# A change to a kernel

A Trainium2 kernel in Tile for eight cores. Each change is traced through the code before it is run; then its result is given, and at the end why.

## The inputs

From the reference program:

~~~python
kernel_name = 'mk_sandwich_d2_jaxref_r8_1e046e'
~~~

The reference program's inputs, by name, type and shape, before any split over the cores:

~~~text
L0_attn_x: bfloat16 [2, 512, 256]
L0_attn_wq: bfloat16 [256, 256]
L0_attn_wk: bfloat16 [64, 256]
L0_attn_wv: bfloat16 [64, 256]
L0_attn_wo: bfloat16 [256, 256]
L0_ffn_W1: bfloat16 [1024, 256]
L0_ffn_W2: bfloat16 [256, 1024]
L0_ffn_W3: bfloat16 [1024, 256]
L1_attn_Wk: bfloat16 [256, 256]
L1_attn_bk: bfloat16 [256]
L1_attn_Wv: bfloat16 [256, 256]
L1_attn_bv: bfloat16 [256]
L1_attn_Wr: bfloat16 [256, 256]
L1_attn_br: bfloat16 [256]
L1_attn_Wo: bfloat16 [256, 256]
L1_attn_bo: bfloat16 [256]
L1_attn_tmk: bfloat16 [256]
L1_attn_tmv: bfloat16 [256]
L1_attn_tmr: bfloat16 [256]
L1_attn_u: bfloat16 [256]
L1_attn_w: bfloat16 [256]
L1_ffn_gate_w: bfloat16 [256, 32]
L1_ffn_wg: bfloat16 [32, 256, 96]
L1_ffn_wu: bfloat16 [32, 256, 96]
L1_ffn_wd: bfloat16 [32, 96, 256]
L1_ffn_sg: bfloat16 [256, 704]
L1_ffn_su: bfloat16 [256, 704]
L1_ffn_sd: bfloat16 [704, 256]
L1_ffn_seg: bfloat16 [256, 1]
~~~

## The kernel

This version passes the check below. Parts that the changes do not touch are left out, as marked.

~~~python
import ml_dtypes
import numpy as np
from contextlib import ExitStack
import concourse.bass as bass
import concourse.tile as tile
from concourse import mybir
from concourse.masks import make_identity
F32 = mybir.dt.float32
BF = mybir.dt.bfloat16
I32 = mybir.dt.int32
F16 = mybir.dt.float16
ENG = mybir.EngineType
NF = 3776
ACT = mybir.ActivationFunctionType
ALU = mybir.AluOpType
AX = mybir.AxisListType
GROUPS = [list(range(8))]
EPS = 1e-5
def input_shard_spec():
    all8 = (("core_a", "core_b", "hbm"), None)
    spec = {n: all8 for n in ("L0_ffn_W1", "L0_ffn_W3", "L0_ffn_W2", "L1_attn_Wk", "L1_attn_Wv", "L1_attn_Wr", "L1_attn_Wo")}
    spec["L0_attn_x"] = ("core_a", None, None)
    return spec
def _hadamard(n):
    h = np.ones((1, 1), np.float32)
    while h.shape[0] < n:
        h = np.block([[h, h], [h, -h]])
    return h
def kernel(tc: tile.TileContext, ins: dict, outs: list) -> None:
    nc = tc.nc
    v, a, g, t, sy = nc.vector, nc.scalar, nc.gpsimd, nc.tensor, nc.sync
    out = outs[0]
    es = ExitStack()
    with es:
        es.enter_context(tc.manual_schedule(engines={ENG.PE, ENG.Activation, ENG.DVE, ENG.SP}))
        sb = es.enter_context(tc.sbuf_pool(name="sb", bufs=1))
        wk2 = es.enter_context(tc.sbuf_pool(name="wk2", bufs=2))
        ps = es.enter_context(tc.psum_pool(name="ps", bufs=1))
        def S(shape, dt=BF, name=None):
            return sb.tile(shape, dt, name=name)
        def PG(shape, dt=F32):
            return ps.tile(shape, dt, name="pg", tag="g", bufs=4)
        def PS2(shape, dt=F32):
            return ps.tile(shape, dt, name="ps2", tag="s", bufs=2)
        x_sb = S([128, 4, 256], BF, "x_sb")
        xv = ins["L0_attn_x"][0, :, :].rearrange("(n p) d -> p n d", p=128)
        for kb in (0, 2):
# ... lines 48 to 50 left out
        sy.dma_start(wkv_n[64:128, :], ins["L0_attn_wv"][:, :])
        def load_nat(name, nm, ob, eng=sy):
            tl = S([128, ob, ins[name].shape[1]], BF, nm)
            eng.dma_start(tl[:], ins[name][:, :].rearrange("(o p) i -> p o i", p=128))
            return tl
# ... lines 56 to 62 left out
        for i, nm in enumerate(("Wk", "Wv", "Wr", "Wo")):
            sy.dma_start(wt_n[:, i, :], ins["L1_attn_" + nm][:, :])
        had_d = nc.inline_tensor((_hadamard(128) / 32.0).astype(ml_dtypes.bfloat16))
        had = S([128, 128], BF, "had")
        sy.dma_start(had[:], had_d[:, :])
        cols = {}
        def load_col(nm):
            c = S([128, 2], BF, "c_" + nm)
            sy.dma_start(c[:], ins["L1_attn_" + nm][:].rearrange("(k p) -> p k", p=128))
            cols[nm] = c
        for nm in ("tmk", "tmv"):
            load_col(nm)
        wo_n = load_nat("L0_attn_wo", "wo_n", 2)
        bo_r = S([1, 256], BF, "bo_r")
        gw = S([128, 2, 33], BF, "gw")
        wgs = S([128, 32, 2, 96], BF, "wgs")
# ... lines 79 to 81 left out
        wds = S([128, 30, 256], BF, "wds")
        def load_exp(dst, nm):
            srcw = ins[nm][:, :, :].rearrange("e (p k) f -> p e (k f)", k=2)
            for q in range(4):
                sy.dma_start(dst[:, 8 * q:8 * q + 8, :, :].rearrange("p e k f -> p e (k f)"), srcw[:, 8 * q:8 * q + 8, :])
        load_exp(wgs, "L1_ffn_wg")
        def late_loads():
            for nm in ("tmr", "u", "w", "bk", "bv", "br"):
                load_col(nm)
            sy.dma_start(bo_r[:], ins["L1_attn_bo"][:].unsqueeze(0))
            sy.dma_start(gw[:, :, 0:32], ins["L1_ffn_gate_w"][:, :].rearrange("(p k) e -> p k e", k=2))
            sy.dma_start(gw[:, :, 32:33], ins["L1_ffn_seg"][:, :].rearrange("(p k) e -> p k e", k=2))
            sy.dma_start(sgs[:], ins["L1_ffn_sg"][:, :].rearrange("(p k) f -> p k f", k=2))
            sy.dma_start(sus[:], ins["L1_ffn_su"][:, :].rearrange("(p k) f -> p k f", k=2))
            load_exp(wus, "L1_ffn_wu")
            sdv, wdv = ins["L1_ffn_sd"], ins["L1_ffn_wd"][:, :, :].rearrange("e f d -> (e f) d")
            sy.dma_start(wds[:, 0:5, :], sdv[0:640, :].rearrange("(n p) d -> p n d", p=128))
            sy.dma_start(wds[0:64, 5, :], sdv[640:704, :])
            sy.dma_start(wds[64:128, 5, :], wdv[0:64, :])
            for n0, n1 in ((0, 8), (8, 16), (16, 23)):
                sy.dma_start(wds[:, 6 + n0:6 + n1, :],
                             wdv[64 + 128 * n0:64 + 128 * n1, :].rearrange("(n p) d -> p n d", p=128))
            sy.dma_start(wds[0:64, 29, :], wdv[3008:3072, :])
# ... lines 105 to 114 left out
        wqT = S([128, 2, 8, 128], BF, "wqT")
        g.memset(wqT[:, :, 4:8, :], 0.0)
        Pb = [S([128, 4, 8, 128], BF, f"P{i}") for i in range(2)]
        for P in Pb:
            for kb in range(1, 4):
                g.memset(P[:, kb, :, 0:32 * kb], 0.0)
        wkT = S([128, 2, 2, 128], BF, "wkT")
        V9 = S([128, 4, 8, 9], F16, "V9")
        onesf = S([128, 128], F32, "onesf")
        ones1 = S([1, 128], BF, "ones1")
        epst = S([128, 1], F32, "epst")
        sums = S([128, 4], F32, "sums")
        hr = S([128, 72], F16, "hr")
        C = S([128, 2, 40], F32, "C")
        v.memset(epst[:], EPS)
        hl = S([128, 2], F32, "hl")
        v.memset(hl[:], 0.0)
        v.memset(hl[0:64, 0:1], 1.0)
        v.memset(hl[64:128, 1:2], 1.0)
        v.memset(hr[:, 0:8], 0.0)
        v.memset(C[:], 0.0)
# ... lines 136 to 141 left out
        j = pid % 4
        b4 = (pid // 4) * 4
        isel = S([128, 160], F16, "isel")
        v.tensor_copy(isel[:, 0:128], ident[:])
        v.tensor_copy(isel[:, 128:160], ident[:, bass.ds(j * 32, 32)])
        id16 = isel[:, 0:128]
        def small(nm):
            return wk2.tile([128, 1], F32, name=nm)
        def rsq(var, eps, tag):
            l = small(tag + "l")
            r = small(tag + "r")
            a.activation(l[:], var, ACT.Ln, bias=eps)
            a.activation(r[:], l[:], ACT.Exp, scale=-0.5)
            return r
        def stats(src, tag):
            st = wk2.tile([128, 6], F32, name=tag + "st")
            mv = wk2.tile([128, 2], F32, name=tag + "mv")
            v.bn_stats(st[:], src)
            v.bn_aggr(mv[:], st[:])
            return mv
        def ln_pair(py, xc, vx, eps, tag, mid=None):
            mv = stats(py, tag)
            r = rsq(mv[:, 1:2], eps, tag + "a")
            junk = wk2.tile([128, 256], F32, name="junk")
            c2 = small(tag + "c2")
            v.scalar_tensor_tensor(junk[:], py, 2.0 / 256, xc, ALU.mult, ALU.mult, accum_out=c2[:])
            t1 = small(tag + "t1")
            v2 = S([128, 1], F32, tag + "v2")
            v.scalar_tensor_tensor(t1[:], mv[:, 1:2], r[:], c2[:], ALU.mult, ALU.add)
            v.scalar_tensor_tensor(v2[:], t1[:], r[:], vx, ALU.mult, ALU.add)
            r2 = rsq(v2[:], epst[:], tag + "b")
            tmp = wk2.tile([128, 256], F32, name="lntmp")
            v.scalar_tensor_tensor(tmp[:], py, r[:], xc, ALU.mult, ALU.add)
            mr = small(tag + "mr")
            v.tensor_tensor(mr[:], mv[:, 0:1], r[:], ALU.mult)
            xh = S([128, 256], F16, tag + "xh")
            v.tensor_scalar(xh[:], tmp[:], mr[:], r2[:], ALU.subtract, ALU.mult)
            xcn = S([128, 256], F32, tag + "xc")
            g.tensor_scalar(xcn[:], tmp[:], mr[:], None, ALU.subtract)
            return xh, xcn, v2
        def to_feature_major(src, dst, step=False, eng=None):
            p = PG([128, 2, 128], F16)
            for k in range(2):
                in_ = src[:, k:256:2] if step else src[:, k * 128:(k + 1) * 128]
                t.transpose(p[:, k, :], in_, id16)
            if eng is v:
                v.tensor_copy(dst, p[:])
            else:
                a.copy(dst, p[:])
        mv4 = S([128, 4, 2], F32, "mv4")
        xh = S([128, 4, 256], F16, "xh")
        xT = S([128, 2, 512], F16, "xT")
        xoT = S([128, 2, 128], F16, "xoT")
        wvT = S([128, 2, 64], BF, "wvT")
        Ksb = S([128, 2, 512], BF, "Ksb")
        Qsb = S([128, 2, 4, 128], BF, "Qsb")
        r4 = []
        pt = {}
        def st_kb(kb):
            st = wk2.tile([128, 6], F32, name="st0")
            v.bn_stats(st[:], x_sb[:, kb, :])
            v.bn_aggr(mv4[:, kb, :], st[:])
            r4.append(rsq(mv4[:, kb, 1:2], epst[:], f"r4{kb}"))
        def ap_kb(kb):
            v.tensor_scalar(xh[:, kb, :], x_sb[:, kb, :], mv4[:, kb, 0:1], r4[kb][:], ALU.subtract, ALU.mult)
        def tr_kb(kb):
            p = PG([128, 2, 160], F32)
            for k in range(2):
                t.matmul(p[:, k, :], lhsT=xh[:, kb, k * 128:(k + 1) * 128], rhs=isel[:], start=True, stop=True)
            pt[kb] = p
        def ev_o(kb):
            v.tensor_copy(xoT[:, :, kb * 32:(kb + 1) * 32], pt[kb][:, :, 128:160])
        def ev_x(kb):
            a.copy(xT[:, :, kb * 128:(kb + 1) * 128], pt[kb][:, :, 0:128])
        def k_proj(kb):
            p = PG([128, 2, 128], F32)
            for s in range(2):
                for k in range(2):
                    t.matmul(p[:, s, :], lhsT=wkT[:, k, s, :], rhs=xT[:, k, kb * 128:(kb + 1) * 128], start=(k == 0), stop=(k == 1))
            v.tensor_scalar(Ksb[:, :, kb * 128:(kb + 1) * 128], p[:], kb1[:], None, ALU.add)
        def q_proj(s, eng):
            p = PG([128, 4, 128], F32)
            for gg in range(4):
                for k in range(2):
                    t.matmul(p[:, gg, :], lhsT=wqT[:, k, 4 * s + gg, :], rhs=xoT[:, k, :], start=(k == 0), stop=(k == 1))
            if eng is v:
                v.tensor_copy(Qsb[:, s, :, :], p[:])
            else:
                a.copy(Qsb[:, s, :, :], p[:])
# ... lines 231 to 233 left out
        v.tensor_copy(mask[:], tri[:, bass.ds(j * 32, 32)])
        def wq_prep(s):
            p = PG([128, 2, 128], BF)
            for k in range(2):
                t.transpose(p[:, k, :], wq_n[:, s, k * 128:(k + 1) * 128], ident[:])
            for k in range(2):
                a.activation(wqT[:, k, 4 * s:4 * s + 4, :].rearrange("p g (r w) -> p r g w", w=32)[:, :, :, 0:8],
                             p[:, k, :].rearrange("p (r g d) -> p r g d", g=4, d=8), ACT.Sign)
        ajunk = S([128, 512], BF, "ajunk")
        st_kb(0)
        st_kb(1)
        ap_kb(0)
        tr_kb(0)
        st_kb(2)
        ap_kb(1)
        pkv = PG([128, 2, 128], BF)
        for k in range(2):
            t.transpose(pkv[:, k, :], wkv_n[:, k * 128:(k + 1) * 128], ident[:])
        a.activation(wkT[:].rearrange("p k s (r w) -> p k (s r) w", w=32)[:, :, :, 0:8],
                     pkv[:, :, 0:64].rearrange("p k (h d) -> p k h d", d=8), ACT.Sign)
        a.activation(ajunk[:, 0:256], wkv_n[:], ACT.Abs, accum_out=sums[:, 3:4])
        st_kb(3)
        ev_o(0)
        tr_kb(1)
        a.activation(wvT[:], pkv[:, :, 64:128], ACT.Sign)
        ap_kb(2)
        v.tensor_scalar(sums[:, 1:3], hl[:], sums[:, 3:4], None, ALU.mult)
        a.activation(ajunk[:], wq_n[:].rearrange("p o i -> p (o i)"), ACT.Abs, accum_out=sums[:, 0:1])
        wq_prep(0)
        ev_x(0)
        ap_kb(3)
        ev_o(1)
        tr_kb(2)
        ev_x(1)
        tr_kb(3)
        psm = PG([128, 4], F32)
        t.matmul(psm[:, 0:3], lhsT=onesf[:], rhs=sums[:, 0:3], start=True, stop=True)
        ev_o(2)
        ev_o(3)
        scl = S([128, 4], F32, "scl")
        v.tensor_scalar(scl[:, 1:3], psm[:, 1:3], 1.0 / 16384, EPS, ALU.mult, ALU.max)
        v.tensor_scalar(scl[:, 0:1], psm[:, 0:1], 1.0 / 65536, EPS, ALU.mult, ALU.max)
        esc = S([128, 1], F32, "esc")
        v.scalar_tensor_tensor(esc[:], scl[:, 0:1], float(1.0 / np.sqrt(8.0)), scl[:, 1:2], ALU.mult, ALU.mult)
        fi = S([1, 1], I32, "fi")
        v.tensor_scalar(fi[:], esc[0:1, :], float(60.0 / 524288), None, ALU.is_gt)
        ev_x(2)
        ev_x(3)
        k_proj(0)
        q_proj(0, a)
        for kb in range(1, 4):
            k_proj(kb)
        flag = nc.values_load(fi[0:1, 0:1], engines=[ENG.PE, ENG.DVE], min_val=0, max_val=1)
        wq_prep(1)
        q_proj(1, v)
        def v_proj():
            p = PG([128, 4, 64], F32)
            for kb in range(4):
                for k in range(2):
                    t.matmul(p[:, kb, :], lhsT=xT[:, k, kb * 128:(kb + 1) * 128], rhs=wvT[:, k, :], start=(k == 0), stop=(k == 1))
            v.tensor_copy(V9[:, :, :, 0:8], p[:].rearrange("p n (h d) -> p n h d", d=8))
# ... lines 295 to 298 left out
        chain = tc.alloc_semaphore("chain")
        with tc.If(flag > 0):
            with tc.tile_critical(sync_engine=ENG.DVE, name="rowmax"):
                n_ = [0]
                def seq(eng, ins_fn):
                    eng.wait_ge(chain, n_[0])
                    ins_fn().then_inc(chain, 1)
                    n_[0] += 1
# ... lines 307 to 332 left out
        def f_res():
            px = PG([128, 256], F32)
            for kb in range(4):
                t.matmul(px[32 * kb:32 * kb + 32, :], lhsT=isel[:, 128:160], rhs=x_sb[:, kb, :], start=True, stop=True,
                         tile_position=(0, 32 * kb))
            v.tensor_copy(xr0[:], px[:])
            st = wk2.tile([128, 6], F32, name="st0")
            v.bn_stats(st[:], xr0[:])
            v.bn_aggr(mv0[:], st[:])
            v.tensor_scalar(xc0[:], xr0[:], mv0[:, 0:1], None, ALU.subtract)
        def f_vo():
            v.tensor_reduce(sums[:, 3:4], wo_n[:].rearrange("p o i -> p (o i)"), axis=AX.X, op=ALU.add,
                            apply_absolute_value=True)
            p = PG([128, 1], F32)
            t.matmul(p[:], lhsT=onesf[:], rhs=sums[:, 3:4], start=True, stop=True)
            v.tensor_scalar(scl[:, 3:4], p[:], 1.0 / 65536, EPS, ALU.mult, ALU.max)
            vo = small("vo")
            v.tensor_tensor(vo[:], scl[:, 2:3], scl[:, 3:4], ALU.mult)
            v.tensor_tensor(vo[:], vo[:], vo[:], ALU.mult)
            v.reciprocal(vo[:], vo[:])
            v.tensor_scalar(epsa[:], vo[:], EPS, None, ALU.mult)
# ... lines 354 to 360 left out
        for i, nm in enumerate(("tmk", "tmv")):
            g.tensor_copy(tms[:, 2 * i, :], cols[nm][:])
            g.tensor_scalar(tms[:, 2 * i + 1, :], cols[nm][:], -1.0, 1.0, ALU.mult, ALU.add)
        def f_w2():
# ... lines 365 to 368 left out
            for i, d in enumerate((4, 2, 1)):
                cv = w2f[i][:].rearrange("p (x two d) f -> p x two d f", two=2, d=d)
                nv = w2f[i + 1][:].rearrange("p (x two d) f -> p x two d f", two=2, d=d)
                if d == 4:
                    A_, B_, C_, D_ = cv[:, 0, 0], cv[:, 0, 1], nv[:, 0, 0], nv[:, 0, 1]
                else:
                    A_, B_, C_, D_ = cv[:, :, 0], cv[:, :, 1], nv[:, :, 0], nv[:, :, 1]
                g.tensor_tensor(C_, A_, B_, ALU.add)
                g.tensor_tensor(D_, A_, B_, ALU.subtract)
        def f_w2h():
            p = PG([128, 256], F32)
            t.matmul(p[:], lhsT=had[:], rhs=w2f[3][:].rearrange("p a b -> p (a b)"), start=True, stop=True)
            v.tensor_copy(s2, p[:])
        def f_w13():
            p = PG([128, 2, 2, 128], BF)
            for w in range(2):
                for k in range(2):
                    t.transpose(p[:, w, k, :], w13_n[:, w, k * 128:(k + 1) * 128], ident[:])
            v.tensor_copy(s13, p[:])
        def f_wt():
            p = PG([128, 4, 2, 32], BF)
            for w in range(4):
                for k in range(2):
                    t.transpose(p[:, w, k, :], wt_n[:, w, k * 128:(k + 1) * 128], ident[0:32, 0:32])
            for w in range(2):
                v.tensor_tensor(s4[:, 2 * w:2 * w + 2], p[:, w].unsqueeze(1).to_broadcast([128, 2, 2, 32]),
                                tms[:, 2 * w:2 * w + 2, :].unsqueeze(3).to_broadcast([128, 2, 2, 32]), ALU.mult)
            v.tensor_copy(s4[:, 4:6], p[:, 2:4])
        cu = S([128, 2], F32, "cu")
        zc = S([128, 2], F32, "zc")
        n2w = S([128, 2], F32, "n2w")
# ... lines 400 to 402 left out
        tmr = S([128, 2], F32, "tmr")
        def consts():
            g.tensor_tensor(cu[:], cols["u"][:], cols["bk"][:], ALU.add)
            g.tensor_tensor(zc[:], cu[:], cols["w"][:], ALU.subtract)
            g.tensor_scalar(n2w[:], cols["w"][:], -2.0, None, ALU.mult)
            g.tensor_scalar(n64w[:], cols["w"][:], -64.0, None, ALU.mult)
            g.tensor_copy(bvf[:], cols["bv"][:])
            g.tensor_copy(brf[:], cols["br"][:])
            g.tensor_copy(tmr[:], cols["tmr"][:])
        def f_send():
            with tc.collective(replica_groups=GROUPS, shared_outs=[rcv[:]], sems=1) as cc:
                (rs,) = cc.sems
                inc = cc.remote_dma_broadcast_einops(rcv[:], snd[:], remote_sem=rs, repeat="R p f -> S p R f")
                cc.wait_inc(rs, inc, acquire=[rcv[:]])
            sy.dma_start(gate[:], rcv[0:1, 7, 1150:1152])
            late_loads()
            consts()
        gate = S([1, 2], BF, "gate")
        def W13(w, k, hb):
            return rcv[:, hb, (2 * w + k) * 128:(2 * w + k + 1) * 128]
        def W2P(hi):
            return rcv[:, :, 512 + 32 * hi:512 + 32 * hi + 32].bitcast(F16)
        wts = S([128, 10, 256], BF, "wts")
        def f_wts():
            g.tensor_copy(wts[:].rearrange("p i (r f) -> p r i f", r=8),
                          rcv[:, :, 768:1088].rearrange("p r (i f) -> p r i f", f=32))
        def WTl(i, k, h):
            return wts[:, 2 * i + k, h * 128:(h + 1) * 128]
        def WTr(i, k):
            o = 768 + (2 * i + k) * 32
            return rcv[:, :, o:o + 32]
        po = ps.tile([128, 32, 9], F32, name="po", tag="g", bufs=4)
# ... lines 435 to 437 left out
        def scores(n):
            gi, kb = items[n]
            s, rp = groups[gi]
            nq = 128 - 32 * kb
            pss = PS2([128, 2, 512], F32)
            for r2 in range(2):
                r = 2 * rp + r2
                t.matmul(pss[:, r2, 0:4 * nq].rearrange("p (g q) -> p g q", g=4),
                         lhsT=Ksb[32 * r:32 * r + 9, s, kb * 128:(kb + 1) * 128],
                         rhs=Qsb[32 * r:32 * r + 9, s, :, 32 * kb:128],
                         start=True, stop=True, tile_position=(32 * r, 0))
            sc_t[n] = pss
        def softexp(n):
            gi, kb = items[n]
            nq = 128 - 32 * kb
            P = Pb[gi % 2]
            a.activation(P[:, kb, :, 32 * kb:128].rearrange("p (r g) q -> p r g q", r=2),
                         sc_t[n][:, :, 0:4 * nq].rearrange("p r (g q) -> p r g q", g=4), ACT.Exp, scale=esc[:])
            ms = P[:, kb, :, 32 * kb:32 * kb + 32]
            v.tensor_tensor(ms, ms, mask[:].unsqueeze(1).to_broadcast([128, 8, 32]), ALU.mult)
        def av(gi, lo=0, hi_=8):
            s, rp = groups[gi]
            h0 = s * 16 + rp * 8
            P = Pb[gi % 2]
            for h in range(h0 + lo, h0 + hi_):
                for kb in range(4):
                    t.matmul(po[:, h, :], lhsT=P[:, kb, h - h0, :], rhs=V9[:, kb, h // 4, :], start=(kb == 0), stop=(kb == 3))
        fillers = {0: [v_proj, f_w2], 1: [f_w13], 2: [f_wt], 3: [f_w2h, f_send, f_wts], 9: [f_res], 11: [f_vo]}
        scores(0)
        scores(1)
        for n in range(16):
# ... lines 469 to 478 left out
        for k in range(2):
            for s in range(2):
                t.transpose(pwo[:, k, s * 128:(s + 1) * 128], wo_n[:, s, k * 128:(k + 1) * 128], ident[:])
        a.activation(woT[:], pwo[:], ACT.Sign)
        av(3)
        rec = S([128, 32], F32, "rec")
        v.reciprocal(rec[:], po[:, :, 8])
        at = S([128, 32, 8], F16, "at")
        v.tensor_tensor(at[:], po[:, :, 0:8], rec[:].unsqueeze(2).to_broadcast([128, 32, 8]), ALU.mult)
        atT = S([128, 2, 128], F16, "atT")
        to_feature_major(at[:].rearrange("p h d -> p (h d)"), atT[:])
        py = PG([128, 256], F32)
        for k in range(2):
            t.matmul(py[:], lhsT=atT[:, k, :], rhs=woT[:, k, :], start=(k == 0), stop=(k == 1))
        xh1, xc1, v1_ = ln_pair(py[:], xc0[:], mv0[:, 1:2], epsa[:], "n1")
        a.preload_act_table(ACT.Silu)
        xT1 = S([128, 2, 128], F16, "xT1")
        to_feature_major(xh1[:], xT1[:], eng=v)
        hT = S([128, 8, 128], BF, "hT")
        for half in range(2):
            p = PS2([128, 2, 4, 128], F32)
            for wi in range(2):
                for hb in range(4):
                    for k in range(2):
                        t.matmul(p[:, wi, hb, :], lhsT=W13(wi, k, 4 * half + hb), rhs=xT1[:, k, :], start=(k == 0), stop=(k == 1))
            sl = wk2.tile([128, 4, 128], F32, name="sl")
            a.activation(sl[:], p[:, 0], ACT.Silu)
            v.tensor_tensor(hT[:, 4 * half:4 * half + 4, :], sl[:], p[:, 1], ALU.mult)
        a.preload_act_table_set("natural_log_exp_and_others")
        py = PG([128, 256], F32)
        for hb in range(8):
            t.matmul(py[:], lhsT=hT[:, hb, :], rhs=W2P(hb), start=(hb == 0), stop=(hb == 7))
        hmask = S([128, 8], F32, "hmask")
        v.tensor_copy(hmask[:], hz[:, bass.ds(j * 8, 8)])
        xh2, xc2, v2_ = ln_pair(py[:], xc1[:], v1_[:], epst[:], "n2")
        XP = S([128, 2, 4, 33], F16, "XP")
# ... lines 515 to 526 left out
        slot = b4 + (j + 3) % 4
# ... lines 528 to 532 left out
        pk = PG([128, 2, 128], F32)
# ... lines 534 to 541 left out
        for (pp, wp) in ((pk, 0), (pv, 2)):
            for h in range(2):
                o_ = pp[:, h, :].rearrange("p (m r) -> p m r", r=32)
                for k in range(2):
                    t.matmul(o_[:, :, 0], lhsT=WTl(wp + 1, k, h), rhs=hx[:, k, :], start=False, stop=(k == 1 and h == 1))
        dm = S([128, 2, 128], F32, "dm")
        ym = S([128, 2, 128], F32, "ym")
        D = S([128, 2, 2, 128], F32, "D")
        E1 = S([128, 2, 128], F32, "E1")
        for h in range(2):
            v.tensor_scalar(dm[:, h, :], pk[:, h, :], zc[:, h:h + 1], 0.0, ALU.add, ALU.min)
        a.activation(D[:, 1], dm[:], ACT.Exp)
        for h in range(2):
            v.tensor_scalar(ym[:, h, :], pk[:, h, :], zc[:, h:h + 1], 0.0, ALU.add, ALU.max)
            a.activation(E1[:, h, :], ym[:, h, :], ACT.Exp, scale=-1.0, bias=n2w[:, h:h + 1])
        ysum = S([128, 8], F32, "ysum")
        cs = S([128, 3, 8], F32, "cs")
        e1m = S([128, 8], F32, "e1m")
        E1v = E1[:].rearrange("p h (m r) -> p (h m) r", r=32)
        E1f = E1[:].rearrange("p h c -> p (h c)")
        for h in range(2):
            v.scalar_tensor_tensor(D[:, 0, h, :], pv[:, h, :], bvf[:, h:h + 1], D[:, 1, h, :], ALU.add, ALU.mult)
        v.tensor_tensor(e1m[:], E1v[:, :, 0], hmask[:], ALU.mult)
        v.memset(E1v[:, :, 0], 0.0)
        v.tensor_reduce(ysum[:], ym[:].rearrange("p h (m r) -> p (h m) r", r=32), axis=AX.X, op=ALU.add)
        for h in range(2):
            a.activation(cs[:, 2, 4 * h:4 * h + 4], ysum[:, 4 * h:4 * h + 4], ACT.Exp, scale=-1.0, bias=n64w[:, h:h + 1])
        A = S([128, 2, 256], F32, "A")
        for q in range(2):
            v.tensor_tensor_scan(A[:, q, :], E1f, D[:, q].rearrange("p h c -> p (h c)"), 0.0, ALU.mult, ALU.add)
        v.tensor_copy(cs[:, 0:2, :], A[:].rearrange("p q (n r) -> p q n r", r=32)[:, :, :, 31])
        cr = S([128, 8, 24], F32, "cr")
        with tc.collective(replica_groups=GROUPS, shared_outs=[cr[:]], sems=1) as cc:
            (rs,) = cc.sems
            inc = cc.remote_dma_broadcast_einops(cr[:], cs[:].rearrange("p q n -> p (q n)"), remote_sem=rs,
                                                 repeat="R p f -> S p R f")
            dx = S([128, 2, 4, 32], F16, "dx")
            v.tensor_tensor(dx[:], XP[:, :, :, 1:33], XP[:, :, :, 0:32], ALU.subtract)
            rin = S([128, 2, 4, 32], BF, "rin")
            for k in range(2):
                v.scalar_tensor_tensor(rin[:, k], dx[:, k], tmr[:, k:k + 1], XP[:, k, :, 0:32], ALU.mult, ALU.add)
            rf = rin[:].rearrange("p k m r -> p k (m r)")
            sg = S([128, 2, 128], F32, "sg")
            sgb = S([128, 2, 128], BF, "sgb")
            a.activation(sg[:], rf, ACT.Exp, scale=-1.0)
            a.activation(sg[:], sg[:], ACT.Ln, bias=onesf[:, 0:1])
            a.activation(sgb[:], sg[:], ACT.Exp, scale=-1.0)
            rsl = S([128, 2, 128], BF, "rsl")
# ... lines 590 to 595 left out
            for h in range(2):
                a.activation(rr[:, h, :], pr[:, h, :], ACT.Identity, bias=brf[:, h:h + 1])
            cc.wait_inc(rs, inc, acquire=[cr[:]])
        ct = S([128, 3, 8, 4], F32, "ct")
        for q in range(3):
            v.tensor_copy(ct[:, q], cr[:, bass.ds(b4, 4), 8 * q:8 * q + 8].rearrange("p j n -> p n j"))
        v.memset(ct[:, 2, 0:8:4, 0:1], 0.0)
        for q in range(2):
            v.tensor_tensor_scan(C[:, q, 1:33], ct[:, 2].rearrange("p n j -> p (n j)"),
                                 ct[:, q].rearrange("p n j -> p (n j)"), 0.0, ALU.mult, ALU.add)
        inj = S([128, 2, 8], F32, "inj")
        for q in range(2):
            v.tensor_tensor(inj[:, q], C[:, q, bass.ds(j, 32)].rearrange("p (n f) -> p n f", f=4)[:, :, 0], e1m[:], ALU.mult)
        Dv = D[:].rearrange("p q h (m r) -> p q (h m) r", r=32)[:, :, :, 0]
        v.tensor_tensor(Dv, Dv, inj[:], ALU.add)
        A2 = S([128, 2, 256], F32, "A2")
        rb = S([128, 256], F32, "rb")
# ... lines 613 to 619 left out
        v.tensor_tensor(wr[:].rearrange("p h c -> p (h c)"), ar[:], rb[:], ALU.mult)
        py = PG([128, 256], F32)
        t.matmul(py[:], lhsT=ones1[:], rhs=bo_r[:], start=True, stop=False)
        for h in range(2):
            t.matmul(py[:], lhsT=wr[:, h, :], rhs=WTr(5, h), start=False, stop=(h == 1))
        xh3, xc3, v3_ = ln_pair(py[:], xc2[:], v2_[:], epst[:], "n3")
        a.preload_act_table(ACT.Silu)
        xT3 = S([128, 2, 128], F16, "xT3")
        to_feature_major(xh3[:], xT3[:], step=True, eng=v)
        x3 = S([128, 256], F32, "x3")
        g.tensor_scalar(x3[:], xc3[:], mv0[:, 0:1], None, ALU.add)
        pg_ = PG([128, 33], F32)
        for k in range(2):
            t.matmul(pg_[:], lhsT=xT3[:, k, :], rhs=gw[:, k, :], start=(k == 0), stop=(k == 1))
        chunks = [("s", 0, 352), ("s", 352, 352)] + [("e", e, 96 * min(5, 32 - e)) for e in range(0, 32, 5)]
        offs = [0]
        for c_ in chunks:
            offs.append(offs[-1] + c_[2])
        pgus = {}
        def gate_up(ci):
            kind, o, w = chunks[ci]
            pgu = PS2([128, 2, 512], F32)
            for wi, (we, ws) in enumerate(((wgs, sgs), (wus, sus))):
                for k in range(2):
                    rhs = ws[:, k, o:o + w] if kind == "s" else we[:, o:o + w // 96, k, :]
                    t.matmul(pgu[:, wi, 0:w], lhsT=xT3[:, k, :], rhs=rhs, start=(k == 0), stop=(k == 1))
            pgus[ci] = pgu
        h_all = S([128, NF], BF, "h_all")
        def act_mul(ci):
            kind, o, w = chunks[ci]
            pgu = pgus[ci]
            s1 = wk2.tile([128, 480], F32, name="s1")
            a.activation(s1[:, 0:w], pgu[:, 0, 0:w], ACT.Silu)
            if kind == "s":
                v.scalar_tensor_tensor(h_all[:, offs[ci]:offs[ci] + w], pgu[:, 1, 0:w], sig[:], s1[:, 0:w], ALU.mult, ALU.mult)
            else:
                for i in range(w // 96):
                    v.scalar_tensor_tensor(h_all[:, offs[ci] + 96 * i:offs[ci] + 96 * i + 96], pgu[:, 1, 96 * i:96 * i + 96],
                                           cw[:, o + i:o + i + 1], s1[:, 96 * i:96 * i + 96], ALU.mult, ALU.mult)
        tgroups = [(b, min(4, 30 - b)) for b in range(0, 30, 4)]
        hTs = {}
        def trans(ti):
            b0, nb = tgroups[ti]
            p = PG([128, 4, 128], BF)
            hTm = wk2.tile([128, 4, 128], BF, name="hTm", bufs=3)
            for i in range(nb):
                m = min(128, NF - (b0 + i) * 128)
                t.transpose(p[0:m, i, :], h_all[:, (b0 + i) * 128:(b0 + i) * 128 + m], ident[:])
            full = nb if (b0 + nb) * 128 <= NF else nb - 1
            a.copy(hTm[:, 0:full], p[:, 0:full])
            if full < nb:
                a.copy(hTm[0:64, full], p[0:64, full])
            hTs[ti] = hTm
        pacc = PG([128, 256], F32)
        def down(ti):
            b0, nb = tgroups[ti]
            for i in range(nb):
                m = min(128, NF - (b0 + i) * 128)
                t.matmul(pacc[:], lhsT=hTs[ti][0:m, i, :], rhs=wds[0:m, b0 + i, :], start=(ti == 0 and i == 0),
                         stop=(ti == len(tgroups) - 1 and i == nb - 1))
# ... lines 680 to 684 left out
        nm = S([128, 1], F32, "nm")
        v.tensor_scalar(nm[:], m8[:, 0:1], -0.5, None, ALU.mult)
        th = S([128, 33], F32, "th")
        a.activation(th[:, 32:33], lg[:, 32:33], ACT.Tanh, scale=0.5)
        a.activation(th[:, 0:32], lg[:, 0:32], ACT.Tanh, scale=0.5, bias=nm[:])
        sig = S([128, 1], F32, "sig")
        v.tensor_scalar(sig[:], th[:, 32:33], 0.5, 0.5, ALU.mult, ALU.add)
        gate_up(1)
        act_mul(0)
        cd = S([128, 32], F32, "cd")
        v.tensor_scalar(cd[:], th[:, 0:32], -1.0, 1.0, ALU.mult, ALU.add)
        v.reciprocal(cd[:], cd[:])
        ce = S([128, 32], F32, "ce")
# ... lines 698 to 702 left out
        cw = S([128, 32], F32, "cw")
        v.tensor_scalar(cw[:], cm[:], csum[:], None, ALU.mult)
        nt = 0
        nd = 0
        for ci in range(1, len(chunks)):
            if ci + 1 < len(chunks):
                gate_up(ci + 1)
            act_mul(ci)
            while nd < nt:
                down(nd)
                nd += 1
            while nt < len(tgroups) and (tgroups[nt][0] + tgroups[nt][1]) * 128 <= offs[ci]:
                trans(nt)
                nt += 1
        while nd < nt:
            down(nd)
            nd += 1
        while nt < len(tgroups):
            trans(nt)
            nt += 1
        a.preload_act_table_set("natural_log_exp_and_others")
        while nd < nt:
            down(nd)
            nd += 1
        mv = stats(pacc[:], "n4")
        r = rsq(mv[:, 1:2], epst[:], "n4a")
        tmp = wk2.tile([128, 256], F32, name="lntmp")
# ... lines 730 to 734 left out
        og = S([128, 8, 256], BF, "og")
        with tc.collective(replica_groups=GROUPS, shared_outs=[og[:]], sems=1) as cc:
            (rs,) = cc.sems
            inc = cc.remote_dma_broadcast_einops(og[:], xo[:], remote_sem=rs, repeat="R p f -> S p R f")
            cc.wait_inc(rs, inc, acquire=[og[:]])
        for m in range(4):
            for bb in range(2):
                eng = sy if bb == 0 else a
                eng.dma_start(out[bb, 128 * m:128 * m + 128, :].rearrange("(jj r) d -> r jj d", r=32),
                              og[32 * m:32 * m + 32, 4 * bb:4 * bb + 4, :])
~~~

## The check

Each version is built for the chip and then run in the instruction-level simulator with its race detector on. The run must end, and the outputs must be finite and agree with the reference within bounds. A version can fail by a data race, a semaphore race, a deadlock, NaN or inf, wrong values, a read of memory that it has not written, or a refusal by the build. The simulator fills memory that was never written with NaN and refuses most reads of bytes that still belong to an earlier tile. Tile gives a tile its slot at its first write; tiles of one tag take their slots in the order in which the code first writes them, while other ready work may be reordered; a deadlock over slots is found when the kernel is built.

## Change 1, to the kernel above

~~~diff
--- before.py
+++ after.py
@@ -66,9 +66,9 @@
         had = S([128, 128], BF, "had")
         sy.dma_start(had[:], had_d[:, :])
         cols = {}
-        def load_col(nm):
+        def load_col(nm, eng=sy):
             c = S([128, 2], BF, "c_" + nm)
-            sy.dma_start(c[:], ins["L1_attn_" + nm][:].rearrange("(k p) -> p k", p=128))
+            eng.dma_start(c[:], ins["L1_attn_" + nm][:].rearrange("(k p) -> p k", p=128))
             cols[nm] = c
         for nm in ("tmk", "tmv"):
             load_col(nm)
@@ -85,12 +85,13 @@
             for q in range(4):
                 sy.dma_start(dst[:, 8 * q:8 * q + 8, :, :].rearrange("p e k f -> p e (k f)"), srcw[:, 8 * q:8 * q + 8, :])
         load_exp(wgs, "L1_ffn_wg")
+        def small_loads():
+            for nm in ("tmr", "u", "w", "bk", "bv", "br"):
+                load_col(nm, g)
+            g.dma_start(bo_r[:], ins["L1_attn_bo"][:].unsqueeze(0))
+            g.dma_start(gw[:, :, 0:32], ins["L1_ffn_gate_w"][:, :].rearrange("(p k) e -> p k e", k=2))
+            g.dma_start(gw[:, :, 32:33], ins["L1_ffn_seg"][:, :].rearrange("(p k) e -> p k e", k=2))
         def late_loads():
-            for nm in ("tmr", "u", "w", "bk", "bv", "br"):
-                load_col(nm)
-            sy.dma_start(bo_r[:], ins["L1_attn_bo"][:].unsqueeze(0))
-            sy.dma_start(gw[:, :, 0:32], ins["L1_ffn_gate_w"][:, :].rearrange("(p k) e -> p k e", k=2))
-            sy.dma_start(gw[:, :, 32:33], ins["L1_ffn_seg"][:, :].rearrange("(p k) e -> p k e", k=2))
             sy.dma_start(sgs[:], ins["L1_ffn_sg"][:, :].rearrange("(p k) f -> p k f", k=2))
             sy.dma_start(sus[:], ins["L1_ffn_su"][:, :].rearrange("(p k) f -> p k f", k=2))
             load_exp(wus, "L1_ffn_wu")
@@ -115,9 +116,6 @@
         wqT = S([128, 2, 8, 128], BF, "wqT")
         g.memset(wqT[:, :, 4:8, :], 0.0)
         Pb = [S([128, 4, 8, 128], BF, f"P{i}") for i in range(2)]
-        for P in Pb:
-            for kb in range(1, 4):
-                g.memset(P[:, kb, :, 0:32 * kb], 0.0)
         wkT = S([128, 2, 2, 128], BF, "wkT")
         V9 = S([128, 4, 8, 9], F16, "V9")
         onesf = S([128, 128], F32, "onesf")
@@ -126,6 +124,8 @@
         sums = S([128, 4], F32, "sums")
         hr = S([128, 72], F16, "hr")
         C = S([128, 2, 40], F32, "C")
+        zer = S([128, 512], BF, "zer")
+        v.memset(zer[:], 0.0)
         v.memset(epst[:], EPS)
         hl = S([128, 2], F32, "hl")
         v.memset(hl[:], 0.0)
@@ -145,6 +145,14 @@
         v.tensor_copy(isel[:, 0:128], ident[:])
         v.tensor_copy(isel[:, 128:160], ident[:, bass.ds(j * 32, 32)])
         id16 = isel[:, 0:128]
+        ajunk = S([128, 512], BF, "ajunk")
+        for P in Pb:
+            for kb in range(1, 4):
+                g.memset(P[:, kb, :, 0:32 * kb], 0.0)
+        def warm(n, cols_=512):
+            pw = PG([128, 512], F32)
+            for _ in range(n):
+                t.matmul(pw[:, 0:cols_], lhsT=zer[:, 0:128], rhs=zer[:, 0:cols_], start=True, stop=True)
         def small(nm):
             return wk2.tile([128, 1], F32, name=nm)
         def rsq(var, eps, tag):
@@ -197,15 +205,13 @@
         Qsb = S([128, 2, 4, 128], BF, "Qsb")
         r4 = []
         pt = {}
-        def st_kb(kb):
-            st = wk2.tile([128, 6], F32, name="st0")
-            v.bn_stats(st[:], x_sb[:, kb, :])
-            v.bn_aggr(mv4[:, kb, :], st[:])
-            r4.append(rsq(mv4[:, kb, 1:2], epst[:], f"r4{kb}"))
+        ptile = []
         def ap_kb(kb):
-            v.tensor_scalar(xh[:, kb, :], x_sb[:, kb, :], mv4[:, kb, 0:1], r4[kb][:], ALU.subtract, ALU.mult)
+            v.tensor_scalar(xh[:, kb, :], x_sb[:, kb, :], mv4[:, kb, 0:1], r4[kb], ALU.subtract, ALU.mult)
         def tr_kb(kb):
-            p = PG([128, 2, 160], F32)
+            if kb % 2 == 0:
+                ptile.append(PS2([128, 2, 512], F32))
+            p = ptile[-1][:, kb % 2, 0:320].rearrange("p (k f) -> p k f", k=2)
             for k in range(2):
                 t.matmul(p[:, k, :], lhsT=xh[:, kb, k * 128:(k + 1) * 128], rhs=isel[:], start=True, stop=True)
             pt[kb] = p
@@ -239,37 +245,54 @@
             for k in range(2):
                 a.activation(wqT[:, k, 4 * s:4 * s + 4, :].rearrange("p g (r w) -> p r g w", w=32)[:, :, :, 0:8],
                              p[:, k, :].rearrange("p (r g d) -> p r g d", g=4, d=8), ACT.Sign)
-        ajunk = S([128, 512], BF, "ajunk")
-        st_kb(0)
-        st_kb(1)
-        ap_kb(0)
-        tr_kb(0)
-        st_kb(2)
-        ap_kb(1)
+        def bn(kb):
+            st = wk2.tile([128, 6], F32, name="st4", bufs=4)
+            v.bn_stats(st[:], x_sb[:, kb, :])
+            return st
+        lr = S([128, 4], F32, "lr")
+        rs4 = S([128, 4], F32, "rs4")
+        def rsq2(k0):
+            a.activation(lr[:, k0:k0 + 2], mv4[:, k0:k0 + 2, 1], ACT.Ln, bias=epst[:])
+            a.activation(rs4[:, k0:k0 + 2], lr[:, k0:k0 + 2], ACT.Exp, scale=-0.5)
+        for kb in range(4):
+            r4.append(rs4[:, kb:kb + 1])
+        warm(8)
+        st0 = bn(0)
+        st1 = bn(1)
+        v.bn_aggr(mv4[:, 0, :], st0[:])
+        v.bn_aggr(mv4[:, 1, :], st1[:])
+        rsq2(0)
+        st2 = bn(2)
+        st3 = bn(3)
+        v.bn_aggr(mv4[:, 2, :], st2[:])
+        v.bn_aggr(mv4[:, 3, :], st3[:])
         pkv = PG([128, 2, 128], BF)
         for k in range(2):
             t.transpose(pkv[:, k, :], wkv_n[:, k * 128:(k + 1) * 128], ident[:])
         a.activation(wkT[:].rearrange("p k s (r w) -> p k (s r) w", w=32)[:, :, :, 0:8],
                      pkv[:, :, 0:64].rearrange("p k (h d) -> p k h d", d=8), ACT.Sign)
+        rsq2(2)
+        ap_kb(0)
+        ap_kb(1)
+        tr_kb(0)
+        tr_kb(1)
+        warm(1, 256)
+        ap_kb(2)
+        ap_kb(3)
         a.activation(ajunk[:, 0:256], wkv_n[:], ACT.Abs, accum_out=sums[:, 3:4])
-        st_kb(3)
-        ev_o(0)
-        tr_kb(1)
-        a.activation(wvT[:], pkv[:, :, 64:128], ACT.Sign)
-        ap_kb(2)
-        v.tensor_scalar(sums[:, 1:3], hl[:], sums[:, 3:4], None, ALU.mult)
         a.activation(ajunk[:], wq_n[:].rearrange("p o i -> p (o i)"), ACT.Abs, accum_out=sums[:, 0:1])
         wq_prep(0)
+        tr_kb(2)
+        tr_kb(3)
         ev_x(0)
-        ap_kb(3)
+        ev_o(0)
         ev_o(1)
-        tr_kb(2)
-        ev_x(1)
-        tr_kb(3)
+        ev_o(2)
+        ev_o(3)
+        v.tensor_scalar(sums[:, 1:3], hl[:], sums[:, 3:4], None, ALU.mult)
         psm = PG([128, 4], F32)
         t.matmul(psm[:, 0:3], lhsT=onesf[:], rhs=sums[:, 0:3], start=True, stop=True)
-        ev_o(2)
-        ev_o(3)
+        k_proj(0)
         scl = S([128, 4], F32, "scl")
         v.tensor_scalar(scl[:, 1:3], psm[:, 1:3], 1.0 / 16384, EPS, ALU.mult, ALU.max)
         v.tensor_scalar(scl[:, 0:1], psm[:, 0:1], 1.0 / 65536, EPS, ALU.mult, ALU.max)
@@ -277,14 +300,14 @@
         v.scalar_tensor_tensor(esc[:], scl[:, 0:1], float(1.0 / np.sqrt(8.0)), scl[:, 1:2], ALU.mult, ALU.mult)
         fi = S([1, 1], I32, "fi")
         v.tensor_scalar(fi[:], esc[0:1, :], float(60.0 / 524288), None, ALU.is_gt)
-        ev_x(2)
-        ev_x(3)
-        k_proj(0)
         q_proj(0, a)
         for kb in range(1, 4):
+            ev_x(kb)
+        wq_prep(1)
+        for kb in range(1, 4):
             k_proj(kb)
+        a.activation(wvT[:], pkv[:, :, 64:128], ACT.Sign)
         flag = nc.values_load(fi[0:1, 0:1], engines=[ENG.PE, ENG.DVE], min_val=0, max_val=1)
-        wq_prep(1)
         q_proj(1, v)
         def v_proj():
             p = PG([128, 4, 64], F32)
@@ -410,13 +433,14 @@
             g.tensor_copy(brf[:], cols["br"][:])
             g.tensor_copy(tmr[:], cols["tmr"][:])
         def f_send():
+            small_loads()
+            consts()
             with tc.collective(replica_groups=GROUPS, shared_outs=[rcv[:]], sems=1) as cc:
                 (rs,) = cc.sems
                 inc = cc.remote_dma_broadcast_einops(rcv[:], snd[:], remote_sem=rs, repeat="R p f -> S p R f")
                 cc.wait_inc(rs, inc, acquire=[rcv[:]])
             sy.dma_start(gate[:], rcv[0:1, 7, 1150:1152])
             late_loads()
-            consts()
         gate = S([1, 2], BF, "gate")
         def W13(w, k, hb):
             return rcv[:, hb, (2 * w + k) * 128:(2 * w + k + 1) * 128]
@@ -462,7 +486,7 @@
             for h in range(h0 + lo, h0 + hi_):
                 for kb in range(4):
                     t.matmul(po[:, h, :], lhsT=P[:, kb, h - h0, :], rhs=V9[:, kb, h // 4, :], start=(kb == 0), stop=(kb == 3))
-        fillers = {0: [v_proj, f_w2], 1: [f_w13], 2: [f_wt], 3: [f_w2h, f_send, f_wts], 9: [f_res], 11: [f_vo]}
+        fillers = {0: [v_proj, f_w2], 1: [f_w13], 2: [f_wt], 6: [f_w2h, f_send, f_wts], 10: [f_res], 12: [f_vo]}
         scores(0)
         scores(1)
         for n in range(16):
@@ -481,15 +505,18 @@
                 t.transpose(pwo[:, k, s * 128:(s + 1) * 128], wo_n[:, s, k * 128:(k + 1) * 128], ident[:])
         a.activation(woT[:], pwo[:], ACT.Sign)
         av(3)
+        warm(3)
         rec = S([128, 32], F32, "rec")
         v.reciprocal(rec[:], po[:, :, 8])
         at = S([128, 32, 8], F16, "at")
         v.tensor_tensor(at[:], po[:, :, 0:8], rec[:].unsqueeze(2).to_broadcast([128, 32, 8]), ALU.mult)
         atT = S([128, 2, 128], F16, "atT")
         to_feature_major(at[:].rearrange("p h d -> p (h d)"), atT[:])
+        warm(1)
         py = PG([128, 256], F32)
         for k in range(2):
             t.matmul(py[:], lhsT=atT[:, k, :], rhs=woT[:, k, :], start=(k == 0), stop=(k == 1))
+        warm(7)
         xh1, xc1, v1_ = ln_pair(py[:], xc0[:], mv0[:, 1:2], epsa[:], "n1")
         a.preload_act_table(ACT.Silu)
         xT1 = S([128, 2, 128], F16, "xT1")
@@ -497,13 +524,16 @@
         hT = S([128, 8, 128], BF, "hT")
         for half in range(2):
             p = PS2([128, 2, 4, 128], F32)
-            for wi in range(2):
-                for hb in range(4):
-                    for k in range(2):
-                        t.matmul(p[:, wi, hb, :], lhsT=W13(wi, k, 4 * half + hb), rhs=xT1[:, k, :], start=(k == 0), stop=(k == 1))
-            sl = wk2.tile([128, 4, 128], F32, name="sl")
-            a.activation(sl[:], p[:, 0], ACT.Silu)
-            v.tensor_tensor(hT[:, 4 * half:4 * half + 4, :], sl[:], p[:, 1], ALU.mult)
+            for q in range(2):
+                for wi in range(2):
+                    for hb in (2 * q, 2 * q + 1):
+                        for k in range(2):
+                            t.matmul(p[:, wi, hb, :], lhsT=W13(wi, k, 4 * half + hb), rhs=xT1[:, k, :], start=(k == 0), stop=(k == 1))
+            for q in range(2):
+                sl = wk2.tile([128, 2, 128], F32, name="sl")
+                a.activation(sl[:], p[:, 0, 2 * q:2 * q + 2], ACT.Silu)
+                h0 = 4 * half + 2 * q
+                v.tensor_tensor(hT[:, h0:h0 + 2, :], sl[:], p[:, 1, 2 * q:2 * q + 2], ALU.mult)
         a.preload_act_table_set("natural_log_exp_and_others")
         py = PG([128, 256], F32)
         for hb in range(8):
@@ -548,22 +578,28 @@
         ym = S([128, 2, 128], F32, "ym")
         D = S([128, 2, 2, 128], F32, "D")
         E1 = S([128, 2, 128], F32, "E1")
-        for h in range(2):
-            v.tensor_scalar(dm[:, h, :], pk[:, h, :], zc[:, h:h + 1], 0.0, ALU.add, ALU.min)
-        a.activation(D[:, 1], dm[:], ACT.Exp)
-        for h in range(2):
-            v.tensor_scalar(ym[:, h, :], pk[:, h, :], zc[:, h:h + 1], 0.0, ALU.add, ALU.max)
-            a.activation(E1[:, h, :], ym[:, h, :], ACT.Exp, scale=-1.0, bias=n2w[:, h:h + 1])
         ysum = S([128, 8], F32, "ysum")
         cs = S([128, 3, 8], F32, "cs")
         e1m = S([128, 8], F32, "e1m")
         E1v = E1[:].rearrange("p h (m r) -> p (h m) r", r=32)
         E1f = E1[:].rearrange("p h c -> p (h c)")
         for h in range(2):
+            v.tensor_scalar(dm[:, h, :], pk[:, h, :], zc[:, h:h + 1], 0.0, ALU.add, ALU.min)
+            a.activation(ym[:, h, :], pk[:, h, :], ACT.Relu, bias=zc[:, h:h + 1])
+        a.activation(D[:, 1], dm[:], ACT.Exp)
+        for h in range(2):
+            a.activation(E1[:, h, :], ym[:, h, :], ACT.Exp, scale=-1.0, bias=n2w[:, h:h + 1])
+        v.tensor_reduce(ysum[:], ym[:].rearrange("p h (m r) -> p (h m) r", r=32), axis=AX.X, op=ALU.add)
+        for h in range(2):
             v.scalar_tensor_tensor(D[:, 0, h, :], pv[:, h, :], bvf[:, h:h + 1], D[:, 1, h, :], ALU.add, ALU.mult)
         v.tensor_tensor(e1m[:], E1v[:, :, 0], hmask[:], ALU.mult)
         v.memset(E1v[:, :, 0], 0.0)
-        v.tensor_reduce(ysum[:], ym[:].rearrange("p h (m r) -> p (h m) r", r=32), axis=AX.X, op=ALU.add)
+        dx = S([128, 2, 4, 32], F32, "dx")
+        rin = S([128, 2, 4, 32], BF, "rin")
+        g.tensor_tensor(dx[:], XP[:, :, :, 1:33], XP[:, :, :, 0:32], ALU.subtract)
+        for k in range(2):
+            g.tensor_scalar(dx[:, k], dx[:, k], tmr[:, k:k + 1], None, ALU.mult)
+        g.tensor_tensor(rin[:], dx[:], XP[:, :, :, 0:32], ALU.add)
         for h in range(2):
             a.activation(cs[:, 2, 4 * h:4 * h + 4], ysum[:, 4 * h:4 * h + 4], ACT.Exp, scale=-1.0, bias=n64w[:, h:h + 1])
         A = S([128, 2, 256], F32, "A")
@@ -575,11 +611,6 @@
             (rs,) = cc.sems
             inc = cc.remote_dma_broadcast_einops(cr[:], cs[:].rearrange("p q n -> p (q n)"), remote_sem=rs,
                                                  repeat="R p f -> S p R f")
-            dx = S([128, 2, 4, 32], F16, "dx")
-            v.tensor_tensor(dx[:], XP[:, :, :, 1:33], XP[:, :, :, 0:32], ALU.subtract)
-            rin = S([128, 2, 4, 32], BF, "rin")
-            for k in range(2):
-                v.scalar_tensor_tensor(rin[:, k], dx[:, k], tmr[:, k:k + 1], XP[:, k, :, 0:32], ALU.mult, ALU.add)
             rf = rin[:].rearrange("p k m r -> p k (m r)")
             sg = S([128, 2, 128], F32, "sg")
             sgb = S([128, 2, 128], BF, "sgb")
@@ -596,16 +627,16 @@
             for h in range(2):
                 a.activation(rr[:, h, :], pr[:, h, :], ACT.Identity, bias=brf[:, h:h + 1])
             cc.wait_inc(rs, inc, acquire=[cr[:]])
+        warm(8)
         ct = S([128, 3, 8, 4], F32, "ct")
-        for q in range(3):
-            v.tensor_copy(ct[:, q], cr[:, bass.ds(b4, 4), 8 * q:8 * q + 8].rearrange("p j n -> p n j"))
+        v.tensor_copy(ct[:], cr[:, bass.ds(b4, 4), :].rearrange("p j (q n) -> p q n j", q=3))
         v.memset(ct[:, 2, 0:8:4, 0:1], 0.0)
         for q in range(2):
             v.tensor_tensor_scan(C[:, q, 1:33], ct[:, 2].rearrange("p n j -> p (n j)"),
                                  ct[:, q].rearrange("p n j -> p (n j)"), 0.0, ALU.mult, ALU.add)
         inj = S([128, 2, 8], F32, "inj")
-        for q in range(2):
-            v.tensor_tensor(inj[:, q], C[:, q, bass.ds(j, 32)].rearrange("p (n f) -> p n f", f=4)[:, :, 0], e1m[:], ALU.mult)
+        v.tensor_tensor(inj[:], C[:, :, bass.ds(j, 32)].rearrange("p q (n f) -> p q n f", f=4)[:, :, :, 0],
+                        e1m[:].unsqueeze(1).to_broadcast([128, 2, 8]), ALU.mult)
         Dv = D[:].rearrange("p q h (m r) -> p q (h m) r", r=32)[:, :, :, 0]
         v.tensor_tensor(Dv, Dv, inj[:], ALU.add)
         A2 = S([128, 2, 256], F32, "A2")
@@ -622,6 +653,7 @@
         t.matmul(py[:], lhsT=ones1[:], rhs=bo_r[:], start=True, stop=False)
         for h in range(2):
             t.matmul(py[:], lhsT=wr[:, h, :], rhs=WTr(5, h), start=False, stop=(h == 1))
+        warm(7)
         xh3, xc3, v3_ = ln_pair(py[:], xc2[:], v2_[:], epst[:], "n3")
         a.preload_act_table(ACT.Silu)
         xT3 = S([128, 2, 128], F16, "xT3")
@@ -638,27 +670,31 @@
         pgus = {}
         def gate_up(ci):
             kind, o, w = chunks[ci]
-            pgu = PS2([128, 2, 512], F32)
+            if ci == 2:
+                pgu = (PG([128, 512], F32), PG([128, 512], F32))
+            else:
+                pt_ = PS2([128, 2, 512], F32)
+                pgu = (pt_[:, 0], pt_[:, 1])
             for wi, (we, ws) in enumerate(((wgs, sgs), (wus, sus))):
                 for k in range(2):
                     rhs = ws[:, k, o:o + w] if kind == "s" else we[:, o:o + w // 96, k, :]
-                    t.matmul(pgu[:, wi, 0:w], lhsT=xT3[:, k, :], rhs=rhs, start=(k == 0), stop=(k == 1))
+                    t.matmul(pgu[wi][:, 0:w], lhsT=xT3[:, k, :], rhs=rhs, start=(k == 0), stop=(k == 1))
             pgus[ci] = pgu
         h_all = S([128, NF], BF, "h_all")
         def act_mul(ci):
             kind, o, w = chunks[ci]
             pgu = pgus[ci]
             s1 = wk2.tile([128, 480], F32, name="s1")
-            a.activation(s1[:, 0:w], pgu[:, 0, 0:w], ACT.Silu)
+            a.activation(s1[:, 0:w], pgu[0][:, 0:w], ACT.Silu)
             if kind == "s":
-                v.scalar_tensor_tensor(h_all[:, offs[ci]:offs[ci] + w], pgu[:, 1, 0:w], sig[:], s1[:, 0:w], ALU.mult, ALU.mult)
+                v.scalar_tensor_tensor(h_all[:, offs[ci]:offs[ci] + w], pgu[1][:, 0:w], sig[:], s1[:, 0:w], ALU.mult, ALU.mult)
             else:
                 for i in range(w // 96):
-                    v.scalar_tensor_tensor(h_all[:, offs[ci] + 96 * i:offs[ci] + 96 * i + 96], pgu[:, 1, 96 * i:96 * i + 96],
+                    v.scalar_tensor_tensor(h_all[:, offs[ci] + 96 * i:offs[ci] + 96 * i + 96], pgu[1][:, 96 * i:96 * i + 96],
                                            cw[:, o + i:o + i + 1], s1[:, 96 * i:96 * i + 96], ALU.mult, ALU.mult)
         tgroups = [(b, min(4, 30 - b)) for b in range(0, 30, 4)]
         hTs = {}
-        def trans(ti):
+        def trans(ti, dve=False):
             b0, nb = tgroups[ti]
             p = PG([128, 4, 128], BF)
             hTm = wk2.tile([128, 4, 128], BF, name="hTm", bufs=3)
@@ -666,9 +702,10 @@
                 m = min(128, NF - (b0 + i) * 128)
                 t.transpose(p[0:m, i, :], h_all[:, (b0 + i) * 128:(b0 + i) * 128 + m], ident[:])
             full = nb if (b0 + nb) * 128 <= NF else nb - 1
-            a.copy(hTm[:, 0:full], p[:, 0:full])
+            cp = v.tensor_copy if dve else a.copy
+            cp(hTm[:, 0:full], p[:, 0:full])
             if full < nb:
-                a.copy(hTm[0:64, full], p[0:64, full])
+                cp(hTm[0:64, full], p[0:64, full])
             hTs[ti] = hTm
         pacc = PG([128, 256], F32)
         def down(ti):
@@ -690,6 +727,7 @@
         sig = S([128, 1], F32, "sig")
         v.tensor_scalar(sig[:], th[:, 32:33], 0.5, 0.5, ALU.mult, ALU.add)
         gate_up(1)
+        gate_up(2)
         act_mul(0)
         cd = S([128, 32], F32, "cd")
         v.tensor_scalar(cd[:], th[:, 0:32], -1.0, 1.0, ALU.mult, ALU.add)
@@ -705,8 +743,8 @@
         nt = 0
         nd = 0
         for ci in range(1, len(chunks)):
-            if ci + 1 < len(chunks):
-                gate_up(ci + 1)
+            if ci + 2 < len(chunks):
+                gate_up(ci + 2)
             act_mul(ci)
             while nd < nt:
                 down(nd)
@@ -714,11 +752,8 @@
             while nt < len(tgroups) and (tgroups[nt][0] + tgroups[nt][1]) * 128 <= offs[ci]:
                 trans(nt)
                 nt += 1
-        while nd < nt:
-            down(nd)
-            nd += 1
         while nt < len(tgroups):
-            trans(nt)
+            trans(nt, nt == len(tgroups) - 1)
             nt += 1
         a.preload_act_table_set("natural_log_exp_and_others")
         while nd < nt:
@@ -737,8 +772,8 @@
             (rs,) = cc.sems
             inc = cc.remote_dma_broadcast_einops(og[:], xo[:], remote_sem=rs, repeat="R p f -> S p R f")
             cc.wait_inc(rs, inc, acquire=[og[:]])
+        engs = [g, sy, a, sy, a, g, sy, a]
         for m in range(4):
             for bb in range(2):
-                eng = sy if bb == 0 else a
-                eng.dma_start(out[bb, 128 * m:128 * m + 128, :].rearrange("(jj r) d -> r jj d", r=32),
-                              og[32 * m:32 * m + 32, 4 * bb:4 * bb + 4, :])
+                engs[2 * m + bb].dma_start(out[bb, 128 * m:128 * m + 128, :].rearrange("(jj r) d -> r jj d", r=32),
+                                           og[32 * m:32 * m + 32, 4 * bb:4 * bb + 4, :])
~~~

### Trace

1. Hunks in order.
 - `load_col` gains `eng`. New `small_loads` puts six columns, `bo_r` and `gw` on the `g` queue.
 - The `P` memsets move down; `zer`, `ajunk` and `warm` are added. `warm` writes a tag "g" tile.
 - `st_kb` becomes `bn` and `rsq2`, with `lr`, `rs4` and tag `st4`. `tr_kb` moves to tag "s".
 - The prologue is reordered, with `wvT` read late from `pkv`.
 - `small_loads` and `consts` go before the first collective; fillers move to 6, 10 and 12.
 - `warm` calls follow. The FFN loop is regrouped with a halved `sl`.
 - `ym` goes through Relu; `dx` and `rin` move to `g`; `ct` and `inj` become single instructions.
 - `gate_up(2)` takes two "g" tiles and the lookahead becomes 2. The last `trans` copies on DVE. Output DMAs use three queues.

2. PSUM budget. Tag "g" has 4 buffers of at most one bank (`[128, 512]` F32 is 2048 bytes). Tag "s" has 2 buffers of two banks. That is 4 + 4 = 8 banks, unchanged. `warm` asks for exactly one bank.

3. Who writes what `warm` reads? `v.memset(zer[:], 0.0)` covers all 512 columns ahead of the definition. Operands are bf16, K=128, M=128, N=512 or 256, each with `start=True`. Nothing reads `pw`, so it is free after its last matmul.

4. Does the long life of `pkv` block slots? The first "g" tiles are warm, `pkv`, warm, `wq_prep(0)`, `psm`, `k_proj(0)`, `q_proj(0)`, `wq_prep(1)`, then `k_proj(1..3)`. `pkv` lives until `a.activation(wvT[:], ...)`. If slots went strictly round, `k_proj(0)` would need `pkv`'s slot and the ACT queue would close a cycle. In the tail, `pacc` lives across `trans(1)` to `trans(7)`, more than four "g" tiles, so slots come from whichever is free. Three slots rotate beside `pkv`.
 ACT order is `wkT`, `rsq2(2)`, two Abs, `wq_prep(0)`, `ev_x(0)`, the `q_proj(0)` copy, `ev_x(1..3)`, `wq_prep(1)`, `wvT`. Each needs only PE work whose own slots are freed by earlier ACT or DVE work. No cycle appears.

5. `ptile`: kb 0 and 1 share one "s" tile, 2 and 3 the other. `[:, kb % 2, 0:320]` split with k=2 gives f=160, one bank per kb. `ev_o` reads 128:160 and `ev_x` reads 0:128 on DVE and ACT, in the same bank. The Trainium skill says two engines in one bank and quadrant at once collide; Tile serializes such pairs within a tensor. `scores(0)` gets the slot after `ev_x(1)`, which precedes it on ACT.

6. Statistics. `st4` has bufs=4 and four tiles. `rsq2(0)` reads `mv4[:, 0:2, 1]` after aggr 0 and 1; `rsq2(2)` reads columns 2 and 3 after theirs. `r4[kb]` is now an access pattern, and `ap_kb` drops its `[:]` to match. `ap_kb(0)` reads `rs4[:, 0:1]`, written by the first call. `q_proj(0)` needs all of `xoT`, and all four `ev_o` stand before it. `kb1` comes from an unseen part above both positions of `k_proj(0)`.

7. `small_loads` on `g`: no cast is added, since the same transfers ran on `sy`, where a cast is not allowed. `gw` is written in columns 0:32 and 32:33, disjoint. `consts()` follows the loads that create `cols["tmr"]` and the rest. `zc`, `bvf` and `brf` are read long after n=6. `f_w2h` fills `s2` ahead of `f_send` in the same filler list; `f_w13` and `f_wt` run at 1 and 2. `W13` and `wts` are used only after the loop. `f_w2` is partly unseen but unmoved. The filler dispatch is left out too.

8. Moved `P` memsets still precede `softexp` in the code, so Tile orders them before `av`. They cover `0:32*kb` and `softexp` writes `32*kb:128`, so all bytes are filled.

9. FFN regrouping: q=0 takes hb 0 and 1, q=1 takes 2 and 3, for both wi. Every k pair is consecutive, so no group is open when another start clears the bank's bits. `hT` slices for half 1, q 1 are 6:8. All eight are covered.

10. WKV: `max(pk+zc, 0)` equals `Relu(pk + zc)`, and Relu is a filler function in every table set. `ysum` reads `ym` after both halves. `e1m` reads `E1v` before its memset, as required. `dx`, `rin`, `XP` and `tmr` are all SBUF, so GpSimd may touch them. All of `XP`'s unseen writers lie above the new place. `dx` in F32 is only more exact.

11. `ct`: source `cr[:, b4:b4+4, :]` becomes p q n j, shape [128,3,8,4], matching `ct`. `inj`: `C[:, :, j:j+32]` has j+32 ≤ 35 < 40 and gives [128,2,8] against broadcast `e1m`. The values are those of the loops.

12. Lookahead. "s" tiles go to chunks 0, 1, 3, 4, 5, 6, 7, 8; chunk 2 has two "g" tiles. `gate_up(3)` reuses chunk 0's slot after `act_mul(0)`. At ci=3, `gate_up(5)` comes before `act_mul(3)` in the code yet needs chunk 3's slot. Is that a cycle? `act_mul(3)` on ACT and DVE needs `gate_up(3)`, `cw` and `s1`, and ahead of it stand `act_mul(2)` and the copy of `trans(0)`, all fed by PE work before `gate_up(5)`. PE merely stalls. At ci=6, `gate_up(8)` waits on `act_mul(6)` alike; ACT's earlier `trans(3)` copy is fed by earlier PE work.

13. "g" in the tail: `pg_`, the pair for chunk 2, then `trans(0)` after `act_mul(2)`, then `pacc`. Four slots suffice. Offsets are 352, 704, 1184, ..., 3584, 3776. `trans(0)` runs at ci=2, `trans(6)` at ci=8. After the loop nt=7 and nd=6; `trans(7)` runs, then `down(6)` and `down(7)`. `hTm` has 3 buffers and 2 are pending. In `trans(7)` full=1 and m=64 for block 29; DVE reads bf16 PSUM into SBUF, which is legal. `down(7)` reads 0:64 there.

14. Space: `sl` shrinks 2048 bytes in total, `zer` adds 1024 and `dx` 512, and eight small names go. Growth is not positive in substance. Output DMAs cover all eight (m, bb) pairs after `wait_inc` acquires `og`.

15. Forecast: no failing line was found. The riskiest access is `gate_up(5)` into a slot whose readers come later in the code; it closes because `act_mul(3)` rests only on earlier PE work. The residual risk is in builder limits on the new access patterns and unseen filler dispatch.

Verdict before the run: it passes the check (chance of passing: 83 in 100).

### Result

The version passed the check.

## Why change 1 passed

A near version deadlocked:

~~~text
concourse.bass_interp.DeadlockException: Deadlock detected!
Tile pg_266 (needed by I-267, InstMatmult from kernel.py::291) is waiting for a slot of tag 'g' of pool 'ps' (bufs=4); all of that tag's slots are held by pg_229, pg_240, pg_254, pg_257.
If the tiles on a line above must be live at the same time, raise bufs= for their tag or give some of them another tag.
Core 0, ins I-269, InstMatmult from kernel.py::223 deadlocked waiting for instruction I-267, InstMatmult from kernel.py::291 to start in instruction I-269
Core 0, ins I-270, InstMatmult from kernel.py::223 deadlocked waiting for instruction I-267, InstMatmult from kernel.py::291 to start in instruction I-270
[cut]
~~~

From that version to this one:

~~~diff
--- before.py
+++ after.py
@@ -206,8 +206,11 @@
         r4 = []
         pt = {}
+        ptile = []
         def ap_kb(kb):
             v.tensor_scalar(xh[:, kb, :], x_sb[:, kb, :], mv4[:, kb, 0:1], r4[kb], ALU.subtract, ALU.mult)
         def tr_kb(kb):
-            p = PG([128, 2, 160], F32)
+            if kb % 2 == 0:
+                ptile.append(PS2([128, 2, 512], F32))
+            p = ptile[-1][:, kb % 2, 0:320].rearrange("p (k f) -> p k f", k=2)
             for k in range(2):
                 t.matmul(p[:, k, :], lhsT=xh[:, kb, k * 128:(k + 1) * 128], rhs=isel[:], start=True, stop=True)
~~~

The place most likely to break is the tag "g" budget in the prologue. `pkv` keeps one of four slots until `a.activation(wvT[:], pkv[:, :, 64:128], ACT.Sign)`, which follows `ev_x(1..3)` on ACT. Those three follow the `q_proj(0, a)` copy there, and PE reaches `q_proj(0)` only after `psm` and `k_proj(0)`.

In the near version `tr_kb` took `PG([128, 2, 160], F32)`. Then `pkv` and the tiles of kb 1, 2 and 3 were all live when `psm` came to its first write: four tiles, four slots. `psm` waits for a slot, `ev_x(1)` waits behind the `q_proj(0)` copy, and that copy waits for matmuls behind `psm`.

The message fits: `pg_266` is refused by "all of that tag's slots are held by pg_229, pg_240, pg_254, pg_257". Counted from the hunk headers, line 291 of the near version is `psm`'s matmul and line 223 is `k_proj`'s, so `pg_266` is `psm`. By the printed order the four holders are `pkv` and the transpose tiles of kb 1, 2 and 3; the tile of kb 0 is already released by `ev_x(0)` and `ev_o(0)`.

Here `ptile.append(PS2([128, 2, 512], F32))` puts the four transposes in two tag "s" tiles, one bank per kb. `psm` then competes only with `pkv`, the two `warm` tiles, which are free after their last matmul, and the `wq_prep(0)` tile, which earlier ACT work releases. Both "s" tiles are read out before `scores(0)` needs one. The rule comes from the message and the printed order.

On a chip. No chip run of this version is shown, and a pass in the simulator leaves that open.

The trace in hindsight. Two wordings are loose: step 1 counts `ajunk` as added, though it only moves up, and step 5 has `ev_x(1)` precede `scores(0)` on ACT, though `scores` runs on PE, where `k_proj(1)`, which needs `ev_x(1)`, stands before it. Steps 4 and 5 decided it: step 4 lists the "g" tiles without the transposes and follows ACT down to `wvT`, and step 5 places kb pairs in two "s" tiles. The recount agrees: chunk ends 352 to 3776, `trans(6)` at ci=8, nt=7 and nd=6 after the loop, `sl` smaller by 2048 bytes.

Step 15 calls `gate_up(5)` the riskiest access. The near run points instead to the prologue's "g" slots, which step 4 closed without saying how tight they had been.

Step 6 (`kb1`), step 7 (filler dispatch) and step 10 (the writers of `XP`) rested on left-out lines. The result settles those doubts for the simulator and for the builder's acceptance of the new access patterns.

To carry over. When a change delays the readers of PSUM tiles on one engine, count the tiles of that tag still live at each later first write, and check whether their release stands on that engine behind work that needs the new tile.
